# A change to a kernel

A Trainium2 kernel in Tile for eight cores. Each change is traced through the code before it is run; then its result is given, and at the end why.

## The inputs

From the reference program:

~~~python
kernel_name = 'mk_recurrent_d1_jaxref_r8_ce0326'
~~~

The reference program's inputs, by name, type and shape, before any split over the cores:

~~~text
L0_attn_x: bfloat16 [16, 256, 128]
L0_attn_x_r: bfloat16 [1, 1, 128]
L0_attn_x_w: bfloat16 [1, 1, 128]
L0_attn_x_k: bfloat16 [1, 1, 128]
L0_attn_x_v: bfloat16 [1, 1, 128]
L0_attn_x_a: bfloat16 [1, 1, 128]
L0_attn_x_g: bfloat16 [1, 1, 128]
L0_attn_W_r: bfloat16 [128, 128]
L0_attn_W_w: bfloat16 [128, 128]
L0_attn_W_k: bfloat16 [128, 128]
L0_attn_W_v: bfloat16 [128, 128]
L0_attn_W_a: bfloat16 [128, 128]
L0_attn_W_g: bfloat16 [128, 128]
L0_attn_W_out: bfloat16 [128, 128]
L0_attn_b_out: bfloat16 [128]
L0_attn_gn_w: bfloat16 [128]
L0_attn_gn_b: bfloat16 [128]
L0_ffn_Wg: bfloat16 [4, 128, 4]
L0_ffn_bg: bfloat16 [4, 4]
L0_ffn_W1: bfloat16 [4, 128, 512]
L0_ffn_b1: bfloat16 [4, 512]
L0_ffn_W2: bfloat16 [4, 512, 128]
L0_ffn_b2: bfloat16 [4, 128]
~~~

## The kernel

This version passes the check below.

~~~python
import ml_dtypes
import numpy as np
from concourse import mybir
from concourse.libnrt import PhysicalAddress, get_dma_mask_from_physical, logical_to_physical_core_id
A = mybir.AluOpType
F = mybir.ActivationFunctionType
ET = mybir.EngineType
X = mybir.AxisListType.X
bf16 = mybir.dt.bfloat16
f32 = mybir.dt.float32
i32 = mybir.dt.int32
P = 128
T = 4
E = 4
C = 4
R = 4
PRE = "L0_attn_"
FFN = "L0_ffn_"
MIX = ["x_k", "x_w", "x_a", "x_v", "x_r", "x_g"]
WN = ["W_k", "W_w", "W_a", "W_v", "W_r", "W_g", "W_out"]
JK, JW, JA, JV, JR, JG = range(6)
N_WARM = 6
HEAD = [(0, 0, (0, 1)), (0, 0, (2, 3)), (0, 1, (0, 1)), (0, 1, (2, 3))] + [(1, None, (c,)) for c in range(4)]
ITEMS = [
    HEAD
    + [(2, None, (c,)) for c in range(4)]
    + [(3, 0, (0, 1)), (3, 0, (2, 3)), (3, 1, (0, 1)), (3, 1, (2, 3))]
] * 4
ITEMS[3] = ITEMS[3][:14] + [(3, 12, (0, 1, 2, 3)), (3, 13, (0, 1, 2, 3))]
def _tiles(hf):
    return range(T) if hf is None else (hf - 10,) if hf >= 10 else (2 * hf, 2 * hf + 1)
def input_shard_spec():
    return {"L0_attn_x": (("core_a", "core_b", "hbm"), None, None)}
def _bc(ap, dim, n):
    u = ap.unsqueeze(dim)
    shape = list(u.shape)
    shape[dim] = n
    return u.broadcast_to(shape)
def kernel(tc, ins, outs):
    nc = tc.nc
    ident_np = np.eye(P, dtype=np.float32)
    blk = np.kron(np.eye(16, dtype=np.float32), np.full((8, 8), 0.125, np.float32))
    cst_np = np.concatenate([ident_np, ident_np - blk, blk], axis=1).astype(ml_dtypes.bfloat16)
    cst_d = nc.inline_tensor(cst_np, name="cst_tab")
    sel_np = np.zeros((4, 2, 2, 256), np.float32)
    for c in range(C):
        sel_np[c, c // 2, c % 2, :] = 1.0
    sel_d = nc.inline_tensor(sel_np.reshape(4, 1024).astype(ml_dtypes.bfloat16), name="sel_tab")
    sl3_np = np.kron(np.eye(4, dtype=np.float32), np.ones((1, P), np.float32))
    sl3_d = nc.inline_tensor(sl3_np.astype(ml_dtypes.bfloat16), name="sl3_tab")
    exp_np = np.zeros((P, T, P), np.float32)
    for t in range(T):
        for d in range(P):
            exp_np[16 * t + d // 8, t, d] = 1.0
    exp_d = nc.inline_tensor(exp_np.reshape(P, T * P).astype(ml_dtypes.bfloat16), name="exp_tab")
    with (
        tc.sbuf_pool(name="const", bufs=1) as cp,
        tc.sbuf_pool(name="work", bufs=1) as wp,
        tc.sbuf_pool(name="hm", bufs=5) as hp,
        tc.sbuf_pool(name="rt", bufs=2) as rp,
        tc.psum_pool(name="ph", bufs=4) as ph,
        tc.psum_pool(name="py", bufs=2) as py,
        tc.psum_pool(name="pc", bufs=1) as pc,
    ):
        with tc.manual_schedule(engines={ET.PE, ET.Activation, ET.DVE, ET.SP, ET.Pool}):
            res = _body(tc, ins, cst_d, exp_d, sel_d, sl3_d, cp, wp, hp, rp, ph, py, pc)
            _gather(tc, outs[0], res, wp)
def _body(tc, ins, cst_d, exp_d, sel_d, sl3_d, cp, wp, hp, rp, ph, py, pc):
    nc = tc.nc
    v, g, s, pe = nc.vector, nc.gpsimd, nc.scalar, nc.tensor
    x_t = cp.tile([P, T, P], bf16, name="x_t")
    cst = cp.tile([P, 3 * P], bf16, name="cst")
    ident, img, blk8 = cst[:, 0:P], cst[:, P : 2 * P], cst[:, 2 * P : 3 * P]
    w1 = cp.tile([P, E, 512], bf16, name="w1")
    w2 = cp.tile([P, E, C, P], bf16, name="w2")
    vecb = cp.tile([P, P], bf16, name="vecb")
    vecm = cp.tile([P, P], bf16, name="vecm")
    bgp = cp.tile([P, R * E], bf16, name="bgp")
    b2x = cp.tile([P, T, P], bf16, name="b2x")
    b2y = cp.tile([P, T, P], bf16, name="b2y")
    cwa = cp.tile([P, P], bf16, name="cwa")
    ctk = cp.tile([P, T, P], f32, name="ctk")
    bop = cp.tile([P, P], bf16, name="bop")
    wg = cp.tile([P, R, E], bf16, name="wg")
    ones = cp.tile([P, P], bf16, name="ones")
    wz = cp.tile([P, 512], bf16, name="wz")
    sel = cp.tile([P, 2, 512], bf16, name="sel")
    sel3 = cp.tile([P, 512], bf16, name="sel3")
    wt = [cp.tile([P, 1, P], bf16, name=f"wt{j}") for j in range(7)]
    W1, W2 = ins[FFN + "W1"], ins[FFN + "W2"]
    nc.sync.dma_start(out=x_t[:], in_=ins["L0_attn_x"][:, :, :].flatten().rearrange("(p t d) -> p t d", p=P, t=T))
    s.dma_start(out=cst[:], in_=cst_d[:, :])
    v.memset(wz[:], 0.0)
    g.memset(sel3[:], 0.0)
    v.memset(vecb[:], 0.0)
    v.memset(sel[:], 0.0)
    v.memset(b2x[:], 0.0)
    v.memset(bop[:], 0.0)
    v.memset(vecm[:], 0.0)
    s.dma_start(out=vecb[0:16, :], in_=ins[FFN + "b1"][:, :].rearrange("e (c f) -> (e c) f", c=C))
    nc.sync.dma_start(out=sel[0:4, :, :], in_=sel_d[:, :].rearrange("k (j n) -> k j n", j=2))
    nc.sync.dma_start(out=w1[:, 0, :], in_=W1[0, :, :])
    nc.sync.dma_start(out=w2[:, 0, :, :], in_=W2[0, :, :].rearrange("(c f) h -> f c h", c=C))
    nc.sync.dma_start(out=w1[:, 1:4, :], in_=W1[1:4, :, :].rearrange("e h f -> h e f"))
    for e in range(1, E):
        nc.sync.dma_start(out=w2[:, e, :, :], in_=W2[e, :, :].rearrange("(c f) h -> f c h", c=C))
    for j, n in enumerate(MIX[4:] + ["gn_w", "gn_b"]):
        src = ins[PRE + n]
        nc.sync.dma_start(out=vecm[4 + j : 5 + j, :], in_=src[0, :, :] if j < 2 else src[:].unsqueeze(0))
    for j, n in enumerate(WN[0:3]):
        nc.sync.dma_start_transpose(out=wt[j][:], in_=ins[PRE + n][:, :])
    for t in range(T):
        nc.sync.dma_start(out=b2x[4 * t : 4 * t + 4, t, :], in_=ins[FFN + "b2"][:, :])
    for j, n in enumerate(WN[3:]):
        nc.sync.dma_start_transpose(out=wt[3 + j][:], in_=ins[PRE + n][:, :])
    expm = cp.tile([P, T, P], bf16, name="expm")
    nc.sync.dma_start(out=expm[:], in_=exp_d[:, :].rearrange("p (t d) -> p t d", t=T))
    nc.sync.dma_start(out=sel3[12:16, :], in_=sl3_d[:, :])
    nc.sync.dma_start(out=bop[0:1, :], in_=ins[PRE + "b_out"][:].unsqueeze(0))
    g.memset(bgp[:], 0.0)
    g.dma_start(out=wg[:], in_=ins[FFN + "Wg"][:, :, :].rearrange("r h e -> h r e"))
    g.dma_start(out=bgp[0:1, :], in_=ins[FFN + "bg"][:, :].flatten().unsqueeze(0))
    for j, n in enumerate(MIX[:4]):
        g.dma_start(out=vecm[j : j + 1, :], in_=ins[PRE + n][0, :, :])
    eps = cp.tile([P, 1], f32, name="eps")
    v.memset(eps[:], 1e-5)
    v.memset(ones[:], 0.0)
    v.memset(ones[0:1, :], 1.0)
    thr = cp.tile([P, E, E], f32, name="thr")
    v.memset(thr[:], 1e-37)
    for e in range(E):
        if e:
            v.memset(thr[:, e, 0:e], 0.0)
        v.memset(thr[:, e, e : e + 1], 3e38)
    cw_pad = [cp.tile([P, P], bf16, name=f"cwp{i}") for i in range(2)]
    for t_ in cw_pad:
        g.memset(t_[:], 0.0)
    g.memset(cwa[:], 0.0)
    g.memset(b2y[:], 0.0)
    for r in range(R):
        for t in range(T):
            q = 16 * r + 4 * t
            nc.sync.dma_start(out=b2y[q : q + 4, t, :], in_=ins[FFN + "b2"][:, :])
    for i in range(N_WARM):
        hw = ph.tile([P, 512], f32, name="h")
        pe.matmul(hw[:], lhsT=wz[:, 0:P], rhs=wz[:], start=True, stop=True)
    st = wp.tile([P, T, 6], f32, name="st")
    mv = wp.tile([P, T, 2], f32, name="mv")
    sd = wp.tile([P, T], f32, name="sd")
    rs = wp.tile([P, T], f32, name="rs")
    xn = wp.tile([P, T, P], bf16, name="xn")
    curb = pc.tile([P, T, P], f32, name="cur")
    cur = [curb[:, 0:2, :], curb[:, 2:4, :]]
    xseq = wp.tile([P, 2, 257], bf16, name="xseq")
    g.memset(xseq[:, :, 0:1], 0.0)
    def stats(hf):
        for t in (2 * hf, 2 * hf + 1):
            v.bn_stats(out=st[:, t, :], in_=x_t[:, t, :])
        for t in (2 * hf, 2 * hf + 1):
            v.bn_aggr(out=mv[:, t, :], in_=st[:, t, :])
        k = slice(2 * hf, 2 * hf + 2)
        s.activation(out=sd[:, k], in_=mv[:, k, 1], func=F.Sqrt, bias=eps[:])
    def recip(hf):
        k = slice(2 * hf, 2 * hf + 2)
        v.reciprocal(out=rs[:, k], in_=sd[:, k])
    def norm1(t):
        v.tensor_scalar(
            out=xn[:, t, :], in0=x_t[:, t, :], scalar1=mv[:, t, 0:1], scalar2=rs[:, t : t + 1],
            op0=A.subtract, op1=A.mult,
        )
    def normT(t):
        pe.matmul(curb[:, t, :], lhsT=xn[:, t, :], rhs=ident, start=(t == 0), stop=False, skip_group_check=True)
    curTs = {}
    def cast(r, hf):
        if hf == 0:
            curTs[r] = hp.tile([P, T, P], bf16, name="curT", bufs=2)
        v.tensor_copy(curTs[r][:, 2 * hf : 2 * hf + 2, :], cur[hf])
    b1t = cp.tile([P, 16], f32, name="b1t")
    hts, hms, ys = {}, {}, {}
    biased = set()
    def ht():
        return ph.tile([P, 512], f32, name="h")
    def bias1(r, k):
        h = hts[r, k] = ht()
        biased.add((r, k))
        pe.matmul(h[:], lhsT=vecb[:], rhs=sel[:, k % 2, :] if k < 8 else sel3[:], start=True, stop=False, skip_group_check=True)
    def seed(r, k):
        e, hf, cs = ITEMS[r][k]
        h = hts[r, k] = ht()
        biased.add((r, k))
        b = e * C + cs[0]
        n = len(cs)
        v.tensor_copy(h[:].rearrange("f (c n) -> f c n", c=n), _bc(b1t[:, b : b + n], 2, 512 // n))
    def mm1(r, k):
        e, hf, cs = ITEMS[r][k]
        pre_b = (r, k) in biased
        apart = k == 0 and not pre_b
        if not pre_b:
            hts[r, k] = [ht(), ht()] if apart else ht()
        curT = curTs[r]
        for i, c in enumerate(cs):
            h = hts[r, k][i] if apart else hts[r, k]
            if hf is None:
                o, rhs = h[:], curT[:].rearrange("h t p -> h (t p)")
            else:
                tl = _tiles(hf)
                w = P * len(tl)
                o = h[:, 0:w] if apart else h[:, w * i : w * i + w]
                rhs = curT[:, tl[0] : tl[-1] + 1, :].rearrange("h t p -> h (t p)")
            pe.matmul(
                o, lhsT=w1[:, e, c * P : (c + 1) * P], rhs=rhs, start=not pre_b, stop=True, skip_group_check=pre_b
            )
    def act(r, k):
        e, hf, cs = ITEMS[r][k]
        h = hts.pop((r, k))
        hm = hms[r, k] = hp.tile([P, 512], bf16, name="hm")
        if (r, k) in biased:
            s.activation(out=hm[:], in_=h[:], func=F.Gelu_apprx_tanh)
            return
        w = 512 // len(cs)
        for i, c in enumerate(cs):
            s.activation(
                out=hm[:, w * i : w * i + w], in_=h[i][:, 0:w] if isinstance(h, list) else h[:, w * i : w * i + w], func=F.Gelu_apprx_tanh,
                bias=b1t[:, e * C + c : e * C + c + 1],
            )
    def mm2(r, k):
        e, hf, cs = ITEMS[r][k]
        hm = hms.pop((r, k))
        key = (r, e, hf if e == 3 else None)
        fresh = key not in ys
        if fresh:
            ys[key] = pc.tile([P, T, P], f32, name="yt", tag="cur") if hf == 13 else py.tile([P, T, P], f32, name="y")
        y = ys[key]
        tiles = _tiles(hf)
        for i, c in enumerate(cs):
            for j, t in enumerate(tiles):
                col = (len(tiles) * P * i if hf is not None else 0) + j * P
                pe.matmul(
                    y[:, t, :], lhsT=hm[:, col : col + P], rhs=w2[:, e, c, :],
                    start=fresh, stop=(c == C - 1), skip_group_check=True,
                )
                fresh = False
    lgs = {}
    def logits(r, hf):
        if hf == 0:
            lgs[r] = pc.tile([P, T, E], f32, name="lg", tag="m")
            pe.matmul(
                lgs[r][:], lhsT=ones[:], rhs=_bc(bgp[:, r * E : (r + 1) * E], 1, T),
                start=True, stop=False, skip_group_check=True,
            )
        for t in (2 * hf, 2 * hf + 1):
            pe.matmul(
                lgs[r][:, t, :], lhsT=curTs[r][:, t, :], rhs=wg[:, r, :], start=False, stop=(t == T - 1),
                skip_group_check=True,
            )
    rt = {}
    def router1(r):
        l = rp.tile([P, T, E], f32, name="l")
        v.tensor_copy(l[:], lgs.pop(r)[:])
        d = rp.tile([P, T, E, E], f32, name="d")
        v.tensor_tensor(out=d[:], in0=_bc(l[:], 2, E), in1=_bc(l[:], 3, E), op=A.subtract)
        gt = rp.tile([P, T, E * E], f32, name="gt")
        v.tensor_tensor(
            out=gt[:], in0=d[:].rearrange("p t e f -> p t (e f)"),
            in1=_bc(thr[:].rearrange("p e f -> p (e f)"), 1, T), op=A.is_ge,
        )
        rk = rp.tile([P, T, E], f32, name="rk")
        v.tensor_reduce(out=rk[:], in_=gt[:].rearrange("p t (e f) -> p t e f", e=E), axis=X, op=A.add)
        m2 = rp.tile([P, T, E], f32, name="m2")
        v.tensor_scalar(out=m2[:], in0=rk[:], scalar1=1.5, scalar2=0.5, op0=A.is_lt, op1=A.mult)
        ml = rp.tile([P, T, E], f32, name="ml")
        v.tensor_tensor(out=ml[:], in0=m2[:], in1=l[:], op=A.mult)
        sm = rp.tile([P, T], f32, name="sm")
        v.tensor_reduce(out=sm[:], in_=ml[:], axis=X, op=A.add)
        df = rp.tile([P, T, E], f32, name="df")
        v.tensor_tensor(out=df[:], in0=l[:], in1=_bc(sm[:], 2, E), op=A.subtract)
        rt[r] = (df, m2)
    cws = {}
    def router2(r):
        df, m2 = rt.pop(r)
        th = rp.tile([P, T, E], f32, name="th")
        s.activation(out=th[:], in_=df[:], func=F.Tanh)
        cw = cws[r] = rp.tile([P, T, E], f32, name="cw")
        v.scalar_tensor_tensor(out=cw[:], in0=th[:], scalar=1.0, in1=m2[:], op0=A.add, op1=A.mult)
        c16 = cw[:].rearrange("p t e -> p (t e)")
        if r < R - 1:
            v.tensor_copy(cw_pad[r % 2][:, 0 : T * E], c16)
            g.tensor_copy(cwa[:, 16 * r : 16 * r + 16], c16)
        else:
            v.tensor_copy(cwa[:, 16 * r : 16 * r + 16], c16)
    def zmul(r, e, hf=None):
        y = ys.pop((r, e, hf))
        k = slice(0, T) if hf is None else slice(2 * hf, 2 * hf + 2)
        z = rp.tile([P, T, P], bf16, name="z", bufs=4)
        v.tensor_tensor(out=z[:, k, :], in0=y[:, k, :], in1=_bc(cws[r][:, k, e], 2, P), op=A.mult)
        return z
    def add(a, b):
        o = rp.tile([P, T, P], bf16, name="a2", bufs=3)
        v.tensor_tensor(out=o[:], in0=a[:], in1=b[:], op=A.add)
        return o
    def tr_acc(hf, z):
        for t in (2 * hf, 2 * hf + 1):
            pe.matmul(
                curb[:, t, :], lhsT=z[:, t, :], rhs=ident, start=False, stop=False, skip_group_check=True
            )
    cwt = {}
    def cwT(r):
        p = pc.tile([P, P], f32, name="cwtp", tag="m")
        pe.matmul(p[:], lhsT=(cw_pad[r % 2] if r < R - 1 else cwa)[:], rhs=ident, start=True, stop=True)
        o = cwt[r] = rp.tile([P, P], bf16, name="cwt")
        v.tensor_copy(o[:], p[:])
    def b2acc(r, hf):
        for t in (2 * hf, 2 * hf + 1):
            pe.matmul(
                curb[:, t, :], lhsT=b2x[:, t, :], rhs=cwt[r][:], start=False, stop=False, skip_group_check=True
            )
    M = {}
    def xcopy(hf):
        for t in (2 * hf, 2 * hf + 1):
            g.tensor_copy(xseq[:, :, 1 + t : 257 : 4], curTs[0][:, t, :].rearrange("h (s p) -> h s p", s=2))
    xms = {}
    def xdiff():
        xx = M["xx"] = wp.tile([P, 512], bf16, name="xx")
        g.tensor_tensor(
            out=xx[:].rearrange("d (s n) -> d s n", s=2), in0=xseq[:, :, 0:256], in1=xseq[:, :, 1:257], op=A.subtract
        )
    def xmix(a, b):
        for j in range(a, b):
            xm0 = wp.tile([P, 512], bf16, name="xmt", bufs=6)
            v.tensor_scalar(out=xm0[:], in0=M["xx"][:], scalar1=M["vt"][:, j : j + 1], scalar2=None, op0=A.mult)
            xm = xms[j] = wp.tile([P, 512], bf16, name=f"xm{j}")
            g.tensor_tensor(
                out=xm[:].rearrange("d (s n) -> d s n", s=2), in0=xm0[:].rearrange("d (s n) -> d s n", s=2),
                in1=xseq[:, :, 1:257], op=A.add,
            )
    def vecs():
        vtm = pc.tile([P, P], bf16, name="vtm", tag="m")
        pe.transpose(vtm[:], vecm[:], ident)
        vt = M["vt"] = cp.tile([P, 8], f32, name="vt")
        v.tensor_copy(vt[:, 0:6], vtm[:, 0:6])
        v.tensor_scalar(out=vt[:, 6:8], in0=vtm[:, 6:8], scalar1=0.25, scalar2=None, op0=A.mult)
        xmix(0, 3)
    bo2 = wp.tile([P, P], bf16, name="bo2")
    def proj(j, pt):
        pe.matmul(pt[:], lhsT=wt[j][:, 0, :], rhs=xms[j][:], start=True, stop=True)
        return pt
    def ptanh(name, pt, scale, dt_):
        o = M[name] = wp.tile([P, 512], dt_, name=name)
        s.activation(out=o[:], in_=pt[:], func=F.Tanh, scale=scale)
    def vproj():
        pt = proj(JV, pc.tile([P, 512], f32, name="vpj", tag="m"))
        uv = M["uv"] = wp.tile([P, 512], f32, name="uv")
        v.scalar_tensor_tensor(out=uv[:], in0=pt[:], scalar=0.25, in1=M["kk"][:], op0=A.mult, op1=A.mult)
    def ucalc():
        u = M["u"] = wp.tile([P, 512], f32, name="u")
        v.scalar_tensor_tensor(out=u[:], in0=M["ta"][:], scalar=1.0, in1=M["uv"][:], op0=A.add, op1=A.mult)
    def decay():
        dec = M["dec"] = wp.tile([P, 2, 256], f32, name="dec")
        v.tensor_scalar(
            out=dec[:].rearrange("d s n -> d (s n)"), in0=M["tw"][:], scalar1=-0.5, scalar2=0.5, op0=A.mult, op1=A.add
        )
        v.memset(dec[:, :, 0:1], 0.0)
    def scan():
        sc = M["sc"] = wp.tile([P, 512], f32, name="sc")
        v.tensor_tensor_scan(
            out=sc[:], data0=M["dec"][:].rearrange("d s n -> d (s n)"), data1=M["u"][:], initial=0.0,
            op0=A.mult, op1=A.add,
        )
    def mcalc():
        m = M["m"] = wp.tile([P, 512], bf16, name="m")
        v.scalar_tensor_tensor(out=m[:], in0=M["tr"][:], scalar=1.0, in1=M["sc"][:], op0=A.add, op1=A.mult)
    def mcenter():
        mcp = pc.tile([P, 512], f32, name="mcp", tag="m")
        pe.matmul(mcp[:], lhsT=img, rhs=M["m"][:], start=True, stop=True)
        mc = M["mc"] = wp.tile([P, 512], bf16, name="mc")
        v.tensor_copy(mc[:], mcp[:])
        sq = M["sq"] = wp.tile([P, 512], bf16, name="sq")
        v.tensor_tensor(out=sq[:], in0=mc[:], in1=mc[:], op=A.mult)
    def var():
        vp = pc.tile([P, T, 16], f32, name="vp", tag="m")
        for t in range(T):
            pe.matmul(
                vp[:, t, :], lhsT=M["sq"][:, P * t : P * t + P], rhs=blk8[:, 0:P:8], start=(t == 0), stop=(t == T - 1),
                skip_group_check=True,
            )
        ve = wp.tile([P, 64], f32, name="ve")
        v.tensor_scalar(
            out=ve[:], in0=vp[:].rearrange("p t g -> p (t g)"), scalar1=0.00064, scalar2=None, op0=A.add
        )
        hi = wp.tile([P, 64], i32, name="hi")
        v.tensor_scalar(out=hi[:], in0=ve[:].bitcast(i32), scalar1=1, scalar2=None, op0=A.logical_shift_right)
        y0 = wp.tile([P, 64], f32, name="y0")
        v.tensor_scalar(
            out=y0[:].bitcast(i32), in0=hi[:], scalar1=-1.0, scalar2=float(0x5F3759DF), op0=A.mult, op1=A.add
        )
        M["ve"], M["y0"] = ve, y0
        newton(0)
        newton(1)
    def newton(it):
        y0, ve = M["y0"], M["ve"]
        q1 = wp.tile([P, 64], f32, name="q1")
        g.tensor_tensor(out=q1[:], in0=y0[:], in1=y0[:], op=A.mult)
        q2 = wp.tile([P, 64], f32, name="q2")
        g.tensor_tensor(out=q2[:], in0=q1[:], in1=ve[:], op=A.mult)
        q3 = wp.tile([P, 64], f32, name="q3")
        g.tensor_scalar(out=q3[:], in0=q2[:], scalar1=-0.5, scalar2=1.5, op0=A.mult, op1=A.add)
        y1 = M["y0"] = wp.tile([P, 64], f32, name="y1")
        out = y1[:] if it == 0 else rpad[:, 0:64]
        g.tensor_tensor(out=out, in0=q3[:], in1=y0[:], op=A.mult)
    rpad = wp.tile([P, P], bf16, name="rpad")
    g.memset(rpad[:], 0.0)
    rtT = wp.tile([P, P], bf16, name="rtT")
    def rsT():
        rp_ = pc.tile([P, P], bf16, name="rsp", tag="m")
        pe.transpose(rp_[:], rpad[:], ident)
        v.tensor_copy(rtT[:], rp_[:])
    def rexp():
        re_ = M["re"] = pc.tile([P, T, P], f32, name="rexp", tag="m")
        for t in range(T):
            pe.matmul(
                re_[:, t, :], lhsT=expm[:, t, :], rhs=rtT[:], start=(t == 0), stop=(t == T - 1), skip_group_check=True
            )
    def gnorm():
        mn = wp.tile([P, 512], bf16, name="mn")
        v.tensor_tensor(out=mn[:], in0=M["re"][:].rearrange("d t p -> d (t p)"), in1=M["mc"][:], op=A.mult)
        mn2 = M["mn2"] = wp.tile([P, 512], bf16, name="mn2")
        g.tensor_scalar(
            out=mn2[:], in0=mn[:], scalar1=M["vt"][:, 6:7], scalar2=M["vt"][:, 7:8], op0=A.mult, op1=A.add
        )
    def gate():
        q = M["q"] = wp.tile([P, 512], bf16, name="q")
        v.scalar_tensor_tensor(out=q[:], in0=M["tg"][:], scalar=1.0, in1=M["mn2"][:], op0=A.add, op1=A.mult)
    def wout():
        sp = pc.tile([P, T, P], f32, name="sp", tag="m")
        pe.matmul(sp[:], lhsT=ones[:], rhs=_bc(bo2[:], 1, T), start=True, stop=False, skip_group_check=True)
        for t in range(T):
            pe.matmul(
                sp[:, t, :], lhsT=M["q"][:, t:512:4], rhs=wt[6][:, 0, :], start=False, stop=(t == T - 1),
                skip_group_check=True,
            )
        M["s2"] = sp
    def misc0():
        v.tensor_scalar(out=bo2[:], in0=bop[:], scalar1=0.5, scalar2=None, op0=A.mult)
    hooks = {
        (0, 4): [vecs],
        (0, 7): [lambda: xmix(3, 6)],
        (1, 1): [misc0, decay],
        (1, 5): [vproj, ucalc],
        (1, 8): [scan],
        (2, 1): [mcenter],
        (2, 3): [var],
        (2, 11): [rsT],
        (3, 2): [rexp],
        (3, 4): [gnorm],
        (3, 5): [gate],
    }
    boundary = {
        0: [(JK, "kk", 1.0, f32), (JW, "tw", 0.5, f32), (JA, "ta", 0.5, f32)],
        1: [(JR, "tr", 0.5, bf16)],
        2: [(JG, "tg", 0.5, bf16)],
    }
    cwt_at = {0: 7, 1: 7, 2: 8, 3: 6}
    stats(0)
    stats(1)
    vtb = pc.tile([P, P], bf16, name="vtb", tag="m")
    pe.transpose(vtb[:], vecb[:], ident)
    bias1(0, 0)
    bias1(0, 1)
    recip(0)
    norm1(0)
    norm1(1)
    normT(0)
    normT(1)
    v.tensor_copy(b1t[:], vtb[:, 0:16])
    recip(1)
    norm1(2)
    cast(0, 0)
    norm1(3)
    mm1(0, 0)
    normT(2)
    normT(3)
    cast(0, 1)
    mm1(0, 1)
    bias1(0, 2)
    bias1(0, 3)
    mm1(0, 2)
    mm1(0, 3)
    logits(0, 0)
    logits(0, 1)
    xcopy(0)
    xcopy(1)
    xdiff()
    router1(0)
    fin = wp.tile([P, T, P], bf16, name="fin")
    pre1 = wp.tile([P, T, P], f32, name="pre1")
    pre2 = wp.tile([P, T, P], f32, name="pre2")
    res = wp.tile([P, T, P], bf16, name="res")
    thf = wp.tile([P, T, P], bf16, name="thf")
    vv = wp.tile([P, T, P], bf16, name="vv")
    tv = wp.tile([P, T, P], bf16, name="tv")
    def finish1(hf):
        y = ys.pop((R - 1, 3, hf))
        for t in _tiles(hf):
            v.scalar_tensor_tensor(
                out=fin[:, t, :], in0=y[:, t, :], scalar=cws[R - 1][:, t, 3:4], in1=pre2[:, t, :], op0=A.mult, op1=A.add
            )
    def fvv(hf, s2):
        k = slice(2 * hf, 2 * hf + 2)
        v.tensor_tensor(out=vv[:, k, :], in0=fin[:, k, :], in1=s2, op=A.mult)
    def ftanh(q):
        s.activation(out=thf[:, q, :], in_=fin[:, q, :], func=F.Tanh, scale=0.5)
    def fres(hf):
        k = slice(2 * hf, 2 * hf + 2)
        v.scalar_tensor_tensor(
            out=tv[:, k, :], in0=thf[:, k, :], scalar=1.0, in1=vv[:, k, :], op0=A.add, op1=A.mult
        )
        v.tensor_tensor(out=res[:, k, :], in0=tv[:, k, :], in1=x_t[:, k, :], op=A.add)
    def fp_b2():
        fp = M["fp"] = pc.tile([P, T, P], f32, name="finp", tag="cur")
        for t in range(T):
            pe.matmul(
                fp[:, t, :], lhsT=cwt[R - 1][:], rhs=b2y[:, t, :], start=(t == 0), stop=(t == T - 1), skip_group_check=True
            )
    for r in range(R):
        last = r == R - 1
        nb = boundary.get(r, ())
        pts = []
        def more_proj(n):
            while len(pts) < min(n, len(nb)):
                pts.append(proj(nb[len(pts)][0], ht()))
        for k in range(16):
            act(r, k)
            if k == (6 if r == 0 else 4):
                router2(r)
            mm2(r, k)
            if k + 4 < 16:
                if not last or k + 4 < 14:
                    mm1(r, k + 4)
            if last and k == 10:
                seed(r, k + 4)
            if last and k == 11:
                bias1(r, 15)
            if last and k in (11, 12):
                mm1(r, k + 3)
            if last and k == 12:
                wout()
            if k == (6 if r == 0 else 5):
                z0 = zmul(r, 0)
                if last:
                    z0c = wp.tile([P, T, P], f32, name="z0c")
                    g.tensor_tensor(out=z0c[:], in0=ctk[:], in1=z0[:], op=A.add)
            if k == cwt_at[r]:
                cwT(r)
            if last and k == 8:
                fp_b2()
            if k == 7:
                z1 = zmul(r, 1)
                if not last:
                    acc = rp.tile([P, T, P], bf16, name="a1", bufs=2)
                    (g if r == 1 else v).tensor_tensor(out=acc[:], in0=z0[:], in1=z1[:], op=A.add)
            if last and k == 7:
                zz = wp.tile([P, T, P], f32, name="zz")
                g.tensor_tensor(out=zz[:], in0=z0c[:], in1=z1[:], op=A.add)
            if last and k == 11:
                v.tensor_tensor(out=pre1[:], in0=M["fp"][:], in1=zz[:], op=A.add)
                y = ys.pop((r, 2, None))
                for t in range(T):
                    v.scalar_tensor_tensor(
                        out=pre2[:, t, :], in0=y[:, t, :], scalar=cws[r][:, t, 2:3], in1=pre1[:, t, :],
                        op0=A.mult, op1=A.add,
                    )
            if k == 11 and not last:
                y2 = ys.pop((r, 2, None))
                z2 = rp.tile([P, T, P], bf16, name="z", bufs=4)
                a2 = rp.tile([P, T, P], bf16, name="a2", bufs=2)
                def z2mul(k):
                    v.tensor_tensor(
                        out=z2[:, k, :], in0=y2[:, k, :], in1=_bc(cws[r][:, k, 2], 2, P), op=A.mult
                    )
                def a2add(k):
                    v.tensor_tensor(out=a2[:, k, :], in0=acc[:, k, :], in1=z2[:, k, :], op=A.add)
                z2mul(slice(0, 2))
                a2add(slice(0, 2))
            if not last:
                if k == 13:
                    b2acc(r, 0)
                    b2acc(r, 1)
                    more_proj(2)
                    z3a = zmul(r, 3, 0)
                    z2mul(slice(2, 4))
                    tr_acc(0, a2)
                    tr_acc(0, z3a)
                    cast(r + 1, 0)
                    a2add(slice(2, 4))
                if k == 15:
                    more_proj(3)
                    for pt, (j, name, sc_, dt_) in zip(pts, nb):
                        ptanh(name, pt, sc_, dt_)
                    z3b = zmul(r, 3, 1)
                    mm1(r + 1, 0)
                    tr_acc(1, a2)
                    tr_acc(1, z3b)
                    cast(r + 1, 1)
                    mm1(r + 1, 1)
                    logits(r + 1, 0)
                    bias1(r + 1, 2)
                    mm1(r + 1, 2)
                    logits(r + 1, 1)
                    if r == 0:
                        bias1(r + 1, 3)
                    mm1(r + 1, 3)
                    g.tensor_tensor(out=ctk[:], in0=(xn if r == 0 else ctk)[:], in1=a2[:], op=A.add)
                    for hf, z3 in ((0, z3a), (1, z3b)):
                        q = slice(2 * hf, 2 * hf + 2)
                        g.tensor_tensor(out=ctk[:, q, :], in0=ctk[:, q, :], in1=z3[:, q, :], op=A.add)
                    if r == 1:
                        mcalc()
                    router1(r + 1)
            else:
                if k == 13:
                    finish1(0)
                    fvv(0, M["s2"][:, 0:2, :])
                if k == 14:
                    finish1(12)
                if k == 15:
                    s2b = wp.tile([P, 2, P], bf16, name="s2b")
                    s.copy(out=s2b[:], in_=M["s2"][:, 2:4, :])
                    ftanh(slice(0, 2))
                    ftanh(slice(2, 3))
                    finish1(13)
                    ftanh(slice(3, 4))
                    fres(0)
                    fvv(1, s2b[:])
                    fres(1)
            for f in hooks.get((r, k), ()):
                f()
    return res
def _gather(tc, out, res, wp):
    nc = tc.nc
    every = wp.tile([P, 8, T, P], bf16, name="every")
    ov = out[:, :, :].flatten().rearrange("(r p t d) -> p r t d", r=8, p=P, t=T)
    near, far = slice(1, 4), slice(4, 8)
    with tc.collective(replica_groups=[list(range(8))], shared_outs=[every[:]], sems=4) as cc:
        for arm in tc.SwitchCoreId([ET.Pool, ET.SP]):
            rank = arm.logical % 8
            base = arm.logical - rank
            phys = [logical_to_physical_core_id(base + r, arm.node_id_4) for r in range(8)]
            masks = [get_dma_mask_from_physical(phys[r], phys[0]) for r in range(8)]
            if rank == 0:
                cc.wait_entry_barrier(synchronizes=[every[:]])
            for hf in range(2):
                k = slice(2 * hf, 2 * hf + 2)
                if rank == 0:
                    nc.sync.dma_start(out=ov[:, 0, k, :], in_=res[:, k, :])
                    for gi, grp in enumerate((near, far)):
                        n = sum(bin(m).count("1") for m in masks[grp])
                        cc.wait_inc(cc.sems[2 * hf + gi], n, acquire=[every[:, grp, k, :]])
                        nc.sync.dma_start(out=ov[:, grp, k, :], in_=every[:, grp, k, :])
                else:
                    pa = PhysicalAddress.from_phys(phys[0], node_id=arm.node_id_4)
                    cc.remote_dma(
                        every[:, rank, k, :], res[:, k, :], remote_sem=cc.sems[2 * hf + (rank >= 4)], pid=pa.pnc,
                        routing_id=pa.rid, dma_engine_mask=masks[rank],
                    )
~~~

## The check

Each version is built for the chip and then run in the instruction-level simulator with its race detector on. The run must end, and the outputs must be finite and agree with the reference within bounds. A version can fail by a data race, a semaphore race, a deadlock, NaN or inf, wrong values, a read of memory that it has not written, or a refusal by the build. The simulator fills memory that was never written with NaN and refuses most reads of bytes that still belong to an earlier tile. Tile gives a tile its slot at its first write; tiles of one tag take their slots in the order in which the code first writes them, while other ready work may be reordered; a deadlock over slots is found when the kernel is built.

## Change 1, to the kernel above

~~~diff
--- before.py
+++ after.py
@@ -229,7 +229,7 @@
         key = (r, e, hf if e == 3 else None)
         fresh = key not in ys
         if fresh:
-            ys[key] = pc.tile([P, T, P], f32, name="yt", tag="cur") if hf == 13 else py.tile([P, T, P], f32, name="y")
+            ys[key] = pc.tile([P, T, P], f32, name="yt", tag="cur") if hf == 12 else ph.tile([P, T, P], f32, name="h") if hf == 13 else py.tile([P, T, P], f32, name="y")
         y = ys[key]
         tiles = _tiles(hf)
         for i, c in enumerate(cs):
@@ -451,15 +451,15 @@
         (2, 3): [var],
         (2, 11): [rsT],
         (3, 2): [rexp],
-        (3, 4): [gnorm],
-        (3, 5): [gate],
+        (3, 5): [gnorm],
+        (3, 7): [gate],
     }
     boundary = {
         0: [(JK, "kk", 1.0, f32), (JW, "tw", 0.5, f32), (JA, "ta", 0.5, f32)],
         1: [(JR, "tr", 0.5, bf16)],
         2: [(JG, "tg", 0.5, bf16)],
     }
-    cwt_at = {0: 7, 1: 7, 2: 8, 3: 6}
+    cwt_at = {0: 7, 1: 7, 2: 8, 3: 5}
     stats(0)
     stats(1)
     vtb = pc.tile([P, P], bf16, name="vtb", tag="m")
@@ -542,7 +542,7 @@
                 bias1(r, 15)
             if last and k in (11, 12):
                 mm1(r, k + 3)
-            if last and k == 12:
+            if last and k == 13:
                 wout()
             if k == (6 if r == 0 else 5):
                 z0 = zmul(r, 0)
@@ -619,18 +619,19 @@
             else:
                 if k == 13:
                     finish1(0)
-                    fvv(0, M["s2"][:, 0:2, :])
                 if k == 14:
                     finish1(12)
                 if k == 15:
-                    s2b = wp.tile([P, 2, P], bf16, name="s2b")
-                    s.copy(out=s2b[:], in_=M["s2"][:, 2:4, :])
+                    s2 = wp.tile([P, T, P], bf16, name="s2")
+                    s.copy(out=s2[:, 0:2, :], in_=M["s2"][:, 0:2, :])
                     ftanh(slice(0, 2))
+                    s.copy(out=s2[:, 2:4, :], in_=M["s2"][:, 2:4, :])
+                    fvv(0, s2[:, 0:2, :])
                     ftanh(slice(2, 3))
+                    fres(0)
                     finish1(13)
                     ftanh(slice(3, 4))
-                    fres(0)
-                    fvv(1, s2b[:])
+                    fvv(1, s2[:, 2:4, :])
                     fres(1)
             for f in hooks.get((r, k), ()):
                 f()
~~~

### Trace

1. The hunks, in order.
 - `mm2`: the y tile for `hf == 12` moves from `py` to `pc` tag `"cur"`, and the y tile for `hf == 13` moves from tag `"cur"` to `ph` as `"h"`.
 - `hooks`: `gnorm` moves from (3,4) to (3,5), and `gate` from (3,5) to (3,7).
 - `cwt_at`: entry 3 goes from 6 to 5. `cwT` writes a tile of `pc` tag `"m"`.
 - `wout()` moves from k 12 to k 13. It writes `sp`, also tag `"m"`.
 - Tail: `fvv(0, ...)` leaves k 13. A bf16 `s2` tile [P,T,P] replaces `s2b`, filled by two `s.copy` calls. `fres(0)` comes earlier.

2. Bank total. `ph` has 4 slots, `py` 2, and `pc` has tags `"cur"` and `"m"` with one slot each. The sum is 8 banks of 2 KiB. Each moved tile is [P,T,P] f32, or 2048 bytes per partition, so it fits one bank. The count is unchanged.

3. Tag `"cur"` for `hf == 12`. Items 14 and 15 of round 3 are `(3, 12, ...)` and `(3, 13, ...)`, with `_tiles(12) = (2,)` and `_tiles(13) = (3,)`. The tag is first written in the order `curb`, `finp` (k 8, `fp_b2`), `yt` (now k 14). Is `finp` still to be read at k 14? Its only reader is `v.tensor_tensor(out=pre1[:], in0=M["fp"][:], ...)` at k 11, written earlier. `curb`'s last access is `cast(3, 1)` in round 2. The order is sound. `finish1(12)` at k 14 follows `mm2(3,14)` and reads only `y[:, 2, :]`, the part written.

4. Tag `"h"` for `hf == 13`. The first writes run h12 (mm1 at k 8), h13 (k 9), h14 (`seed` at k 10), h15 (`bias1` at k 11), then the y tile at k 15. Are four slots occupied then? `act(3,12)`, `act(3,13)`, `act(3,14)` and `act(3,15)` all stand ahead of `mm2(3,15)`, so the slot of h12 is already free. The first matmul has `start=fresh`, true, which as the Trainium skill's PSUM page states clears the bits of that whole bank, and no other live tile shares it. `finish1(13)` reads `y[:, 3, :]` only. This closes.

5. Tag `"m"` in round 3, one slot. The tiles in code order follow from the hooks running at the end of each k, by `for f in hooks.get((r, k), ()): f()`, while `if k == cwt_at[r]: cwT(r)` stands earlier in the same trip.
 - Before round 3: `lg`, written by `logits(3, ...)`, is read by `router1(3)` at the end of round 2.
 - k 2, hook: `rexp` writes `re_`, four PE matmuls, kept in `M["re"]`.
 - k 4: `router2(3)` writes `cwa`, so the input of `cwT` exists at k 5.
 - k 5, body: `cwT(3)` makes `p = pc.tile(..., tag="m")` and writes it with `pe.matmul(p[:], ...)`.
 - k 5, hook: `gnorm` reads `in0=M["re"][:]` on the Vector engine.
 The old order was `gnorm` at the end of k 4 and `cwT` at k 6. The new order puts the write of the next tile of the tag ahead of the last read of the previous one.

6. Can the matmul into `p` get its slot? The slot holds `re_`, which is released only after all its accessors, `gnorm`'s multiply included. So the PE matmul of `cwT` waits for that Vector instruction.

7. Can `gnorm`'s multiply run first? `cwT` goes on with `v.tensor_copy(o[:], p[:])` on the Vector engine, which reads `p` and so waits for the same PE matmul. The body is inside `tc.manual_schedule(engines={ET.PE, ET.Activation, ET.DVE, ET.SP, ET.Pool})`, which names the Vector engine, so its instructions are taken in written order. In that order the copy of `p` precedes `gnorm`'s multiply. The Trainium skill's PSUM page describes the Vector queue as strict FIFO. The cycle is: matmul into `p` waits on `gnorm`; `gnorm` stands behind the copy of `p`; the copy waits on the matmul.

8. Could another order break the cycle? If the Vector engine's ready work were moved past the copy, `gnorm` could go first, since it needs only `re_` and `mc`, both written. The manual schedule over all five engines speaks against such a move. The other `"m"` users keep the rule that each reader precedes the next writer: `vproj` (1,5) before `cwT` at k 7; `mcenter` (2,1), `var` (2,3), `cwT` at k 8, `rsT` (2,11). Only round 3 now inverts it.

9. `gate` at (3,7) follows `gnorm` and precedes `wout` at k 13, which reads `M["q"]`. `wout`'s `sp` follows `p`, whose reader stands at k 5. No fault here.

10. The tail. `s2[:, 0:2, :]` is written by `s.copy` from PSUM, which ScalarE may read, before `fvv(0, ...)` reads it. `s2[:, 2:4, :]` likewise precedes `fvv(1, ...)`. `fres(0)` follows `ftanh(slice(0, 2))` and `fvv(0, ...)`. `finish1(0)` fills `fin[:, 0:2, :]` at k 13. `fvv(1, ...)` reads tiles 2 and 3 after `finish1(12)` and `finish1(13)`. These close.

11. Weighing. The y tile moves, the later `wout` and the new tail hold. The inversion over the single `"m"` slot in trip k 5 of round 3 is a cycle between PE and the Vector engine on the written order, met when the schedule is built, before any value is computed. The forecast is a deadlock; the remaining doubt is whether the Vector order may be changed.

Verdict before the run: it deadlocks (chance of passing: 7 in 100).

### Result

The version deadlocked.

~~~text
concourse.bass_interp.DeadlockException: Deadlock detected!
Tile cwtp_1132 (needed by I-1133, InstMatmult from kernel.py::309) is waiting for a slot of tag 'm' of pool 'pc' (bufs=1); all of that tag's slots are held by rexp_1092.
If the tiles on a line above must be live at the same time, raise bufs= for their tag or give some of them another tag.
Core 0, ins I-1135, InstTensorCopy from kernel.py::311 deadlocked waiting for instruction I-1133, InstMatmult from kernel.py::309 to complete in instruction I-1135
Core 0, ins I-1137, InstTensorTensor from kernel.py::425 deadlocked waiting for instruction I-1135, InstTensorCopy from kernel.py::311 to start in instruction I-1137
Core 0, ins I-1139, InstTensorScalarPtr from kernel.py::427 deadlocked waiting for instruction I-1137, InstTensorTensor from kernel.py::425 to complete in instruction I-1139
Core 0, ins I-1142, InstMatmult from kernel.py::238 deadlocked waiting for instruction I-1133, InstMatmult from kernel.py::309 to start in instruction I-1142
Core 0, ins I-1143, InstMatmult from kernel.py::238 deadlocked waiting for instruction I-1142, InstMatmult from kernel.py::238 to start in instruction I-1143
Core 0, ins I-1144, InstMatmult from kernel.py::238 deadlocked waiting for instruction I-1142, InstMatmult from kernel.py::238 to start in instruction I-1144
Core 0, ins I-1145, InstMatmult from kernel.py::238 deadlocked waiting for instruction I-1143, Ins
~~~

## Trying a fix

Steps 5 to 7 found it: cwtp_1132, needed by I-1133, waits for rexp_1092 in tag 'm' (bufs=1); copy I-1135 waits for I-1133, and gnorm's multiply I-1137 waits behind I-1135. The repair returns only cwT(3) to trip 6, leaving gnorm at its new (3, 5).

~~~diff
--- before.py
+++ after.py
@@ -460,5 +460,5 @@
         2: [(JG, "tg", 0.5, bf16)],
     }
-    cwt_at = {0: 7, 1: 7, 2: 8, 3: 5}
+    cwt_at = {0: 7, 1: 7, 2: 8, 3: 6}
     stats(0)
     stats(1)
~~~

The hook at (3, 5) now reads rexp before the matmul of trip 6 needs the slot, and fp_b2 at k 8 still finds cwt[3]. Tag "m" then runs rexp, cwtp, sp, each read before the next write. The bank total stays 8. The fault may have hidden one in the moved y tiles or the tail, but their slots and reads close in the code. The bf16 rounding of the first half of s2 is a small risk to the bounds. Chance of passing: 93 in 100.

The patched version passed the check.

The run confirms that the build completes and the outputs stay within bounds with `gnorm` at `(3, 5)`; the patched version was not run on a chip. The patch cures the fault and gives up only the move of `cwT(3)` to k 5. Putting `gnorm` back at `(3, 4)` would, by the code, also place the read first, since that hook ends the trip before; no run tested it.

## Why change 1 failed

The deciding rule is that a tile needs a free slot of its tag, and that a slot is freed only after the last use of the tile in it; the message states the first half. The written order of the Vector instructions comes from `tc.manual_schedule(...)`. Before the change, `gnorm` at `(3, 4)` stood ahead of `cwT` at k 6, so `rexp` was read before `cwtp` was written.

On a chip. The build stops while the instructions are being ordered, so no program exists and nothing reaches a chip.

The trace in hindsight. The forecast was right. Steps 5 to 7 decided it. The doubt left open in steps 8 and 11, whether the Vector order may change, is settled by the message: `gnorm`'s multiply waits for the copy of `p` to start. Steps 3, 4 and 10 are supported by the patched version, which keeps those edits.

To carry over. When the first write of a tile of a one-slot tag, or the last use of the tile before it, moves under a manual schedule, list the tag's first writes and last uses in code order, with the body of a trip before its hooks. A last use that stands ahead of the next tile's first write is safe. One that stands behind it deadlocks if it waits for that write, through the order of its engine or through data.
